# A change to a kernel

A Trainium2 kernel in raw Bass. Each change is traced through the code before it is run; then its result is given, and at the end why.

## The inputs

From the reference program:

~~~python
kernel_name = 'mk_seq_postln_d1_jaxref_r8_8416f4'
_drawn_inputs = setup_inputs
def setup_inputs(seed: int=0):
    np.random.seed(seed)
    _w = jnp.asarray
    def _L0_attn_setup():
        import jax, jax.numpy as jnp
        import numpy as np
        INFTY_APPROX = 1e+30
        ROTARY_BASE = 10000.0
        D_HEAD = 128
        def rope(x, base=ROTARY_BASE):
            *_, length, width = x.shape
            half = width // 2
            positions = jnp.arange(length)[:, None].astype(jnp.float32)
            ang_freqs = jnp.power(base, -jnp.arange(half) / half)[None, :]
            radians = positions * ang_freqs
            cos = jnp.cos(radians).astype(x.dtype)[None, None]
            sin = jnp.sin(radians).astype(x.dtype)[None, None]
            even, odd = jnp.split(x, 2, axis=-1)
            return jnp.concatenate([even * cos - odd * sin, even * sin + odd * cos], axis=-1)
        key = jax.random.key(seed)
        ks = jax.random.split(key, 5)
        B, T, M, H, D = (2, 256, 128, 8, D_HEAD)
        x = jax.random.normal(ks[0], (B, T, M), dtype=jnp.float32)
        scale = M ** (-0.5)
        wq = jax.random.normal(ks[1], (M, H, D), dtype=jnp.float32) * scale
        wk = jax.random.normal(ks[2], (M, H, D), dtype=jnp.float32) * scale
        wv = jax.random.normal(ks[3], (M, H, D), dtype=jnp.float32) * scale
        wo = jax.random.normal(ks[4], (H, D, M), dtype=jnp.float32) * scale
        return {'x': x, 'wq': wq, 'wk': wk, 'wv': wv, 'wo': wo}
    _L0_attn_in = _L0_attn_setup()
    def _L0_ffn_setup():
        import jax, jax.numpy as jnp
        import numpy as np
        EPS = 1e-12
        def rms_norm(t, gamma):
            n = jnp.maximum(jnp.linalg.norm(t, axis=-1, keepdims=True), EPS)
            scale = jnp.sqrt(jnp.asarray(t.shape[-1], t.dtype))
            return t / n * scale * gamma
        key = jax.random.key(seed)
        ks = jax.random.split(key, 4)
        b, s, d = (4, 512, 128)
        e, t = (8, 64)
        hidden = 4 * d
        return {'x': jax.random.normal(ks[0], (b, s, d), dtype=jnp.float32), 'gamma_x': jnp.ones((d,), dtype=jnp.float32), 'gamma_slot': jnp.ones((d,), dtype=jnp.float32), 'slot_embeds': jax.random.normal(ks[1], (e, t, d), dtype=jnp.float32), 'w1': jax.random.normal(ks[2], (d, hidden), dtype=jnp.float32) * (1.0 / np.sqrt(d)), 'w2': jax.random.normal(ks[3], (hidden, d), dtype=jnp.float32) * (1.0 / np.sqrt(hidden))}
    _L0_ffn_in = _L0_ffn_setup()
    _d = {'L0_attn_x': _L0_attn_in['x'], 'L0_attn_wq': _L0_attn_in['wq'], 'L0_attn_wk': _L0_attn_in['wk'], 'L0_attn_wv': _L0_attn_in['wv'], 'L0_attn_wo': _L0_attn_in['wo'], 'L0_ffn_gamma_x': _L0_ffn_in['gamma_x'], 'L0_ffn_gamma_slot': _L0_ffn_in['gamma_slot'], 'L0_ffn_slot_embeds': _L0_ffn_in['slot_embeds'], 'L0_ffn_w1': _L0_ffn_in['w1'], 'L0_ffn_w2': _L0_ffn_in['w2']}
    _x0 = _d['L0_attn_x']
    _d['L0_attn_x'] = jax.random.normal(jax.random.fold_in(jax.random.key(seed), 1), (8, 1024, 128), dtype=_x0.dtype)
    del _x0
    return _d
def setup_inputs(seed=0):
    import zlib
    import numpy as np
    out = dict(_drawn_inputs(seed))
    spreads = {'L0_ffn_gamma_x': (1.0, 0.2), 'L0_ffn_gamma_slot': (1.0, 0.2)}
    factors = {}
    for name, (base, spread) in spreads.items():
        noise = np.random.default_rng([zlib.crc32(name.encode()), seed]).standard_normal(out[name].shape)
        drawn = base * np.exp(spread * noise) if base else spread * noise
        out[name] = jnp.asarray(drawn.astype(out[name].dtype))
    for name, factor in factors.items():
        out[name] = (out[name] * factor).astype(out[name].dtype)
    return out
~~~

## The kernel

This version passes the check below. Parts that the changes do not touch are left out, as marked.

~~~python
from contextlib import ExitStack
import numpy as np
import concourse.bass as bass
from concourse import mybir
P = 128
BANK = 512
ALU = mybir.AluOpType
ACT = mybir.ActivationFunctionType
AX = mybir.AxisListType
F32 = mybir.dt.float32
F32R = mybir.dt.float32r
BF16 = mybir.dt.bfloat16
# ... lines 13 to 15 left out
WQ_HI, WQ_LO, WK_HI, WK_LO = range(4)
# ... lines 17 to 19 left out
    def sb(self, name, shape, dt):
        return self.ctx.enter_context(self.nc.sbuf_tensor(name, shape, dt))
    def ps(self, name, shape):
        return self.ctx.enter_context(self.nc.psum_tensor(name, shape, F32))
    def sem(self, name):
        return self.ctx.enter_context(self.nc.semaphore(name))
def matmul_split(pe, out, stat_hi, stat_lo, mov_hi, mov_lo, start, stop):
    pe.matmul(out, stat_hi, mov_hi, start=start, stop=False, skip_group_check=True)
    pe.matmul(out, stat_hi, mov_lo, start=False, stop=False, skip_group_check=True)
    return pe.matmul(out, stat_lo, mov_hi, start=False, stop=stop, skip_group_check=True)
def wait_apart(eng, sem, value, ticks):
    eng.wait_ge(sem, value)
    eng.sem_inc(ticks, 1)
def f32(ap):
    return ap.bitcast(F32)
class Kept:
    def __init__(self, s, H, T):
        self.w = s.sb("w_all", [P, H, 4, P], F32R)
        self.wvo = s.sb("wvo_all", [P, H, P], F32)
        self.x_rows = s.sb("x_rows", [P, T // P, P], F32)
        self.x_t = s.sb("x_t", [P, 2, T], F32R)
        self.x_whole = s.sb("x_whole", [P, T], F32)
def prepare_block(nc, x, wq, wk, wv, wo, kept):
    B, T, M = x.shape
    H = wq.shape[1]
    NT = T // P
    with ExitStack() as ctx:
# ... lines 47 to 51 left out
        ps_x = s.ps("ps_x", [P, T])
# ... lines 53 to 60 left out
        def _(sp):
# ... lines 62 to 65 left out
        def _(pool):
# ... lines 67 to 71 left out
        def _(act):
# ... lines 73 to 76 left out
            act.activation(kept.x_whole[:, :], ps_x[:, :], ACT.Copy).then_inc(x_copied, 1)
            act.wait_ge(x_copied, 1)
            act.activation(kept.x_t[:, 0, :], kept.x_whole[:, :], ACT.Copy).then_inc(x_hi, 1)
            act.wait_ge(wv_turned, 1)
            act.activation(wv_t[:, :, :], ps_w[:, 0, :].rearrange("p (h m) -> p h m", h=H),
                           ACT.Copy).then_inc(wv_copied, 1)
            act.wait_ge(wvo_made, 1)
            act.activation(kept.wvo[:, :, :], ps_w[:, 1, :].rearrange("p (h m) -> p h m", h=H),
                           ACT.Copy).then_inc(wvo_copied, 1)
        @block.vector
        def _(dve):
            for i, (hi, lo, scale) in enumerate(((WQ_HI, WQ_LO, 1.0 / P), (WK_HI, WK_LO, 1.0))):
                dve.wait_ge(w_landed[i], 16)
                raw = w_raw[:, i, :].rearrange("p (h d) -> p h d", h=H)
                dve.tensor_scalar(kept.w[:, :, hi, :], raw, scale, None, ALU.mult).then_inc(qk_split, 1)
                dve.wait_ge(qk_split, 2 * i + 1)
                dve.scalar_tensor_tensor(kept.w[:, :, lo, :], raw, scale, f32(kept.w[:, :, hi, :]),
                                         ALU.mult, ALU.subtract).then_inc(qk_split, 1)
                if i == 0:
                    dve.wait_ge(x_hi, 1)
                    dve.tensor_tensor(kept.x_t[:, 1, :], kept.x_whole[:, :], f32(kept.x_t[:, 0, :]),
                                      ALU.subtract).then_inc(x_lo, 1)
        @block.tensor
        def _(pe):
# ... lines 101 to 115 left out
def rope_tables(T, D):
    half = D // 2
    freq = np.power(np.float32(ROTARY_BASE), -np.arange(half, dtype=np.float32) / np.float32(half))
    ang = (np.arange(T, dtype=np.float32)[:, None] * freq.astype(np.float32)[None, :]).T
    cos, sin = np.cos(ang).astype(np.float32), np.sin(ang).astype(np.float32)
    return np.concatenate([cos, cos]), np.concatenate([-sin, sin])
SLOT_TILES = ((7,), (6,), (5,), (4,), (3, 2), (1, 0))
TILES = (7, 6, 5, 4, 3, 2, 1, 0)
TURN_BANKS = tuple(
    [(s, [(t, 0, 4)]) if half == 0 else (s, [(t, 4, t + 1)])
     for s, t in enumerate((7, 6, 5, 4)) for half in range(2)]
# ... lines 127 to 132 stand in the diff
SCORE_FILLS = (F_S7, F_S6, F_S5, F_S4, F_S32, F_S10)
def attention_block(nc, x, kept, rope_c, rope_s, y_t, B, H, T):
    NT = T // P
    D = P
    assert NT == 8 and H % 2 == 0
    width = {t: P * (t + 1) for t in TILES}
    p_at, at = {}, 0
    for t in TILES:
# ... lines 141 to 143 left out
    K_ALL, Q_FIRST, Q_REST = range(3)
    PARTS = ((1, slice(0, T)), (0, slice(6 * P, T)), (0, slice(0, 6 * P)))
    with ExitStack() as ctx:
        s = Scope(nc, ctx)
        rope = s.sb("rope", [P, 2, T], F32)
        w_in = [s.sb(f"w_in{i}", [P, 4, D], F32R) for i in range(2)]
        wvo_in = [s.sb(f"wvo_in{i}", [P, D], F32) for i in range(2)]
        x_in = [s.sb(f"x_in{i}", [P, 2, T], F32R) for i in range(2)]
# ... lines 152 to 161 stand in the diff
        inv = s.sb("inv", [P, 2, NT], F32)
        ident = s.sb("ident1", [P, P], F32)
        ident_b = s.sb("ident_b", [P, P], BF16)
        mask_b = s.sb("mask_b", [P, P], BF16)
        zeros_b = s.sb("zeros_b", [P, BANK], BF16)
        ps_slot = s.ps("ps_slot", [P, 2, T])
        ps_turn = s.ps("ps_turn", [P, 2, BANK])
        ps_y = s.ps("ps_y", [P, 2, BANK])
        consts, ticks = s.sem("consts"), s.sem("ticks")
        x_rows_landed, x_turned = s.sem("x_rows_landed"), s.sem("x_turned1")
        x_copied, x_hi, x_lo = s.sem("x_copied1"), s.sem("x_hi1"), s.sem("x_lo1")
        rope_landed = s.sem("rope_landed")
        w_landed = [s.sem(f"w_landed{i}") for i in range(2)]
        x_landed = [s.sem(f"x_landed_a{i}") for i in range(2)]
        filled = s.sem("filled")
        turned = s.sem("turned")
        pv_done = s.sem("pv_done")
# ... lines 179 to 186 stand in the diff
        exped = s.sem("exped")
        qk_raw, turn_copied = s.sem("qk_raw"), s.sem("turn_copied")
        y_copied, y_free = s.sem("y_copied"), s.sem("y_free")
        normed = s.sem("normed")
# ... lines 191 to 203 stand in the diff
        def _(sp):
            def load_w(head, par):
                sp.dma_start(f32(w_in[par][:, :, :]), f32(kept.w[:, head, :, :])).then_inc(w_landed[par], 16)
                sp.dma_start(wvo_in[par][:, :], kept.wvo[:, head, :]).then_inc(w_landed[par], 16)
            def load_x(par):
                sp.dma_start(f32(x_in[par][:, :, :]), f32(kept.x_t[:, :, :])).then_inc(x_landed[par], 16)
                sp.dma_start(xw_in[par][:, :], kept.x_whole[:, :]).then_inc(x_landed[par], 16)
            def load_x_rows(batch):
                sp.dma_start(kept.x_rows[:, :, :], x[batch, :, :].rearrange("(t p) m -> p t m", p=P))\
                  .then_inc(x_rows_landed, 16)
            def swap(which, raw_count):
                sp.wait_ge(qk_raw, raw_count)
                for half in range(2):
                    sp.dma_start(swapped[which][64 * half:64 * half + 64, :],
                                 unrot[which][64 - 64 * half:128 - 64 * half, :]).then_inc(swap_landed[which], 16)
            load_w(0, 0)
            load_x(0)
            sp.dma_start(rope[:, 0, :], rope_c).then_inc(rope_landed, 16)
            sp.dma_start(rope[:, 1, :], rope_s).then_inc(rope_landed, 16)
# ... lines 223 to 259 left out
        def _(pool):
            pool.memset(ident[:, :], 0.0).then_inc(consts, 1)
            pool.memset(ident_b[:, :], 0.0).then_inc(consts, 1)
            pool.memset(mask_b[:, :], 0.0).then_inc(consts, 1)
            pool.memset(zeros_b[:, :], 0.0).then_inc(consts, 1)
            pool.memset(y_out[:, :], 0.0).then_inc(y_free, 1)
            pool.wait_ge(consts, 4)
            for m in (ident, ident_b):
                pool.affine_select(out=m[:, :], in_=m[:, :], compare_op=ALU.not_equal, fill=1.0,
# ... lines 269 to 277 stand in the diff
                    tile = probs[:, p_at[t]:p_at[t] + width[t]]
# ... lines 279 to 291 stand in the diff
                norm(head_no + 1, 1 - par, 1)
            with pool.Fori(0, B) as b:
                wait_apart(pool, x_hi, b + 1, ticks)
                pool.tensor_tensor(kept.x_t[:, 1, :], kept.x_whole[:, :], f32(kept.x_t[:, 0, :]),
                                   ALU.subtract).then_inc(x_lo, 1)
                with pool.Fori(0, H // 2) as pair:
                    for par in range(2):
                        head(b * H + pair * 2 + par, par)
        @block.scalar
        def _(act):
            def exp(head_no, par, slot_no):
                for i, t in enumerate(SLOT_TILES[slot_no]):
                    c = stat_col[t]
                    act.wait_ge(maxed, head_no * NT + c + 1)
                    src = slot(SCORE_FILLS[slot_no], par)[:, i * BANK:i * BANK + width[t]]
                    last = act.activation(probs[:, p_at[t]:p_at[t] + width[t]], src, ACT.Exp,
                                          bias=neg_max[:, par, c:c + 1], accum_out=sums[:, par, c:c + 1])
                last.then_inc(exped, 1)
            def raw(which, fill_no, fill, par):
                act.wait_ge(filled, fill_no)
                act.activation(unrot[which][:, :], slot(fill, par), ACT.Copy).then_inc(qk_raw, 1)
# ... lines 313 to 319 stand in the diff
                    last = act.activation(dst, src, ACT.Copy)
                last.then_inc(turn_copied, 1)
            act.sem_inc(turn_copied, 2)
            act.sem_inc(y_copied, 1)
            raw(0, 1, 1, 0)
            raw(1, 2, 2, 0)
            split_hi(K_ALL, 0, 1)
            split_hi(Q_FIRST, 0, 1)
            split_hi(Q_REST, 0, 1)
            exp(0, 0, 0)
            exp(0, 0, 1)
            def head(head_no, par):
                nxt = 1 - par
                for part in (K_ALL, Q_FIRST, Q_REST):
                    act.wait_ge(lo_made[part], head_no + 1)
                raw(0, head_no * FILLS + F_Q, F_Q, par)
                raw(1, head_no * FILLS + F_K, F_K, par)
                copy_turn(head_no, par, 0)
                exp(head_no, par, 2)
                copy_turn(head_no, par, 1)
                copy_turn(head_no, par, 2)
                copy_turn(head_no, par, 3)
                exp(head_no, par, 3)
                copy_turn(head_no, par, 4)
                copy_turn(head_no, par, 5)
                copy_turn(head_no, par, 6)
                copy_turn(head_no, par, 7)
                exp(head_no, par, 4)
                split_hi(K_ALL, nxt, head_no + 2)
                exp(head_no, par, 5)
                split_hi(Q_FIRST, nxt, head_no + 2)
                copy_turn(head_no, par, 8)
                copy_turn(head_no, par, 9)
                copy_turn(head_no, par, 10)
                split_hi(Q_REST, nxt, head_no + 2)
                exp(head_no + 1, nxt, 0)
                exp(head_no + 1, nxt, 1)
            with act.Fori(0, B) as b:
                act.wait_ge(x_turned, b + 1)
                for par in range(2):
                    act.wait_ge(x_landed[par], b * (16 * H) + 32)
                for half in range(2):
                    act.activation(kept.x_whole[:, half * BANK:(half + 1) * BANK], ps_turn[:, half, :],
                                   ACT.Copy).then_inc(x_copied, 1)
                act.wait_ge(x_copied, b * 2 + 2)
                act.activation(kept.x_t[:, 0, :], kept.x_whole[:, :], ACT.Copy).then_inc(x_hi, 1)
# ... lines 366 to 370 left out
                act.activation(y_out[:, :].rearrange("p (g c) -> p g c", g=2), ps_y[:, :, :],
                               ACT.Copy).then_inc(y_copied, 1)
        @block.vector
        def _(dve):
            dve.wait_ge(rope_landed, 32)
            def rowmax(head_no, par, slot_no):
                fill = SCORE_FILLS[slot_no]
                dve.wait_ge(filled, head_no * FILLS + fill)
                for i, t in enumerate(SLOT_TILES[slot_no]):
                    c = stat_col[t]
                    dve.tensor_reduce(neg_max[:, par, c:c + 1], slot(fill, par)[:, i * BANK:i * BANK + width[t]],
                                      AX.X, ALU.max, negate=True).then_inc(maxed, 1)
            def invert(head_no, par, slot_no):
                dve.wait_ge(exped, head_no * 6 + slot_no + 1)
                c = stat_col[SLOT_TILES[slot_no][0]]
# ... lines 386 to 410 stand in the diff
                rowmax(head_no, par, 1)
                split_lo(Q_REST, par, head_no + 1)
                invert(head_no, par, 0)
                invert(head_no, par, 1)
            def copy_v(fill_no, fill, par, v_par):
# ... lines 416 to 422 stand in the diff
            copy_v(F_V0, F_V0, 0, 0)
            split_lo(K_ALL, 0, 1)
            split_lo(Q_FIRST, 0, 1)
# ... lines 426 to 445 stand in the diff
            with dve.Fori(0, B) as b:
                with dve.Fori(0, H // 2) as pair:
                    for par in range(2):
                        head(b * H + pair * 2 + par, par)
        @block.tensor
        def _(pe):
            pe.wait_ge(consts, 7)
            def project_qk(which, w_par, fill, par):
                hi, lo = ((WQ_HI, WQ_LO), (WK_HI, WK_LO))[which]
                for c in range(2):
                    cols = slice(c * BANK, (c + 1) * BANK)
                    last = matmul_split(pe, slot(fill, par)[:, cols], w_in[w_par][:, hi, :], w_in[w_par][:, lo, :],
                                        x_in[w_par][:, 0, cols], x_in[w_par][:, 1, cols], True, True)
                last.then_inc(filled, 1)
            def project_v(w_par, fill, par):
                for t in range(NT):
                    cols = slice(t * P, (t + 1) * P)
                    last = pe.matmul(slot(fill, par)[:, cols], xw_in[w_par][:, cols], wvo_in[w_par][:, :],
                                     start=True, stop=True)
                last.then_inc(filled, 1)
            def scores(of_par, slot_no, fill, par):
                q, k = qk[of_par]
                for i, t in enumerate(SLOT_TILES[slot_no]):
                    rows = slice(t * P, (t + 1) * P)
                    for c0 in range(0, width[t], BANK):
                        n = min(BANK, width[t] - c0)
                        out = slot(fill, par)[:, i * BANK + c0:i * BANK + c0 + n]
                        pe.matmul(out, q[:, 0, rows], k[:, 0, c0:c0 + n], start=True, stop=False,
                                  skip_group_check=True)
                        if c0 + n == width[t]:
                            pe.matmul(out[:, n - P:n], ident_b[:, :], mask_b[:, :], start=False, stop=False,
                                      skip_group_check=True)
                        pe.matmul(out, q[:, 0, rows], k[:, 1, c0:c0 + n], start=False, stop=False,
                                  skip_group_check=True)
                        last = pe.matmul(out, q[:, 1, rows], k[:, 0, c0:c0 + n], start=False, stop=True,
                                         skip_group_check=True)
                last.then_inc(filled, 1)
            def turn(b, head_no, par, slot_no):
                c = max(stat_col[t] for t in SLOT_TILES[slot_no])
                pe.wait_ge(normed, head_no * NT + c + 1)
                if slot_no == 0:
                    pe.wait_ge(x_copied, b * 2 + 2)
                for bank_no, (from_slot, parts) in enumerate(TURN_BANKS):
# ... lines 489 to 494 stand in the diff
                            last = pe.transpose(ps_turn[:, bank, at:at + P],
                                                probs[:, p_at[t] + j * P:p_at[t] + (j + 1) * P], ident[:, :])
                            at += P
# ... lines 498 to 505 stand in the diff
                for g in range(2):
                    pe.matmul(ps_y[:, g, :], zeros_b[:, 0:P], zeros_b[:, :], start=True, stop=False,
                              skip_group_check=True)
            pe.wait_ge(w_landed[0], 32)
            pe.wait_ge(x_landed[0], 32)
            project_qk(0, 0, 1, 0)
            project_qk(1, 0, 2, 0)
            pe.wait_ge(qk_raw, 1)
            project_v(0, F_V0, 0)
            pe.wait_ge(lo_made[K_ALL], 1)
            pe.wait_ge(lo_made[Q_FIRST], 1)
            scores(0, 0, F_S7, 0)
            pe.wait_ge(v_copied, 1)
            scores(0, 1, F_S6, 0)
            def head(b, head_no, par, inputs):
# ... lines 521 to 527 left out
                pe.wait_ge(qk_raw, head_no * 2 + 3)
# ... lines 529 to 531 left out
                pe.wait_ge(qk_raw, head_no * 2 + 4)
                scores(par, 3, F_S4, par)
                turn(b, head_no, par, 1)
                pe.wait_ge(exped, head_no * 6 + 3)
                project_v(nxt, F_V, par)
                turn(b, head_no, par, 2)
                pe.wait_ge(exped, head_no * 6 + 4)
                scores(par, 4, F_S32, par)
                turn(b, head_no, par, 3)
# ... lines 541 to 546 stand in the diff
                turn(b, head_no, par, 5)
                pe.wait_ge(lo_made[K_ALL], head_no + 2)
                pe.wait_ge(lo_made[Q_FIRST], head_no + 2)
                pe.wait_ge(exped, head_no * 6 + 5)
                scores(nxt, 0, F_S7_NEXT, par)
                pe.wait_ge(exped, head_no * 6 + 6)
                scores(nxt, 1, F_S6_NEXT, par)
                pe.wait_ge(turn_copied, head_no * NB_TURN + 2 + NB_TURN)
                weigh(par, 0, 0, 4).then_inc(pv_done, 1)
            with pe.Fori(0, B) as b:
                pe.wait_ge(x_rows_landed, b * 16 + 16)
                pe.wait_ge(turn_copied, b * (H * NB_TURN) + 2)
# ... lines 559 to 572 left out
F_ROWS = (F_D0, F_D1, F_D2, F_D3, F_C0, F_C1, F_C2, F_C3)
def ffn_block(nc, x, y_t, gamma_x, gamma_slot, slots, w1, w2, out):
    B, T, D = x.shape
    N = slots.shape[0] * slots.shape[1]
    F = w1.shape[1]
    NT, NC, FC = T // P, N // P, F // P
    assert D == P and N == BANK and F == BANK and NT == 8 and B % 2 == 0 and B >= 4
    with ExitStack() as ctx:
        s = Scope(nc, ctx)
        y_in = s.sb("y_in", [P, T], F32)
# ... lines 583 to 586 left out
        z_t = s.sb("z_t", [P, 2, T], F32R)
        rows_n = s.sb("rows_n", [P, 4, T], F32)
        rows_s = s.sb("rows_s", [P, 4, N], F32)
        disp = s.sb("disp", [P, NT, N], F32)
        comb = s.sb("comb", [P, 2, NC, T], F32R)
# ... lines 592 to 594 left out
        o_t = s.sb("o_t", [P, T], F32)
# ... lines 596 to 618 left out
        ps_slot = s.ps("ps_slot1", [P, 2, T])
        ps_turn = s.ps("ps_turn1", [P, 2, BANK])
        ps_acc = s.ps("ps_acc", [P, 2, BANK])
        w_landed, in_landed = s.sem("w_landed1"), s.sem("in_landed_f")
        consts, setup, se_norm = s.sem("consts1"), s.sem("setup"), s.sem("se_norm")
        ticks, dve_ticks = s.sem("ticks1"), s.sem("dve_ticks")
# ... lines 625 to 632 left out
        disp_dve, turn_lo, zt_lo = s.sem("disp_dve"), s.sem("turn_lo1"), s.sem("zt_lo")
# ... lines 634 to 642 left out
        def count(b, fill):
            return b * FFN_FILLS + (2 + fill)
        def row_tile(i, k):
            src = slot(F_ROWS[k])
            if i < 4:
                return src, rows_n[:, i, :]
            return src[:, (i % 2) * BANK:(i % 2 + 1) * BANK], rows_s[:, i % 4, :]
        def disp_view(bank_no):
            c, half = bank_no // 2, bank_no % 2
            return disp[:, 4 * half:4 * half + 4, c * P:(c + 1) * P]
        def comb_view(bank_no, part):
            t = bank_no - 8
            return comb[:, part, :, t * P:(t + 1) * P]
        def turn_src(bank_no):
            return ps_turn[:, bank_no % 2, :].rearrange("p (j c) -> p j c", c=P)
        block = ctx.enter_context(nc.Block())
        @block.sync
        def _(sp):
# ... lines 661 to 685 left out
        def _(pool):
# ... lines 687 to 695 left out
            def step(ins, base):
                Steps.at += 1
                ins.then_inc(ln_step, 1)
                wait_apart(pool, ln_step, base + Steps.at, ticks)
            def mean_rstd(which, base):
                step(pool.tensor_scalar(neg_mean[:, which, :], mv[:, which, :, 0], -1.0, 1.0, ALU.mult, ALU.mult), base)
                step(pool.tensor_scalar(power[:, which, :], mv[:, which, :, 1], LN_EPS, 1.0, ALU.add, ALU.mult), base)
                step(pool.tensor_tensor(rstd[:, which, :], power[:, which, :], minus_half[:, :], ALU.pow), base)
            def first_norm(stats_count, base):
                wait_apart(pool, stats_b, stats_count, ticks)
                mean_rstd(0, base)
                step(pool.tensor_tensor(rms[:, :], mv[:, 0, :, 1], rstd[:, 0, :], ALU.mult), base)
                step(pool.tensor_tensor(rms[:, :], rms[:, :], rstd[:, 0, :], ALU.mult), base)
                step(pool.tensor_scalar(rms[:, :], rms[:, :], 1e-24 / D, 1.0, ALU.max, ALU.mult), base)
                step(pool.tensor_tensor(rms[:, :], rms[:, :], minus_half[:, :], ALU.pow), base)
                pool.tensor_tensor(z_scale[:, :], rms[:, :], rstd[:, 0, :], ALU.mult).then_inc(norm1_known, 1)
            def second_norm(b, base):
                wait_apart(pool, stats2_b, b + 1, ticks)
                mean_rstd(1, base)
            def output_rows(b):
                wait_apart(pool, out_free, b * 16 + 1, ticks)
                for t in range(NT):
                    pool.tensor_scalar(out_row[:, t, :], res2[:, t, :], neg_mean[:, 1, t:t + 1],
                                       rstd[:, 1, t:t + 1], ALU.add, ALU.mult).then_inc(out_made, 1)
            def norm_rows(b, i):
                wait_apart(pool, inverted, b * 12 + i + 1, ticks)
                _, row = row_tile(i, 0)
                pool.tensor_scalar(row, row, inv[:, i:i + 1], 1.0, ALU.mult, ALU.mult).then_inc(normed, 1)
            pool.wait_ge(setup, NC)
            step(pool.tensor_scalar(rms[:, 0:NC], rms[:, 0:NC], 1e-24, 1.0, ALU.max, ALU.mult), 0)
            step(pool.tensor_tensor(rms[:, 0:NC], rms[:, 0:NC], minus_half[:, 0:NC], ALU.pow), 0)
            for c in range(NC):
                last = pool.tensor_scalar(se_row[:, c, :], se_raw[:, c, :], rms[:, c:c + 1], float(D) ** 0.5,
                                          ALU.mult, ALU.mult)
# ... lines 730 to 757 left out
        def _(act):
            def exp(b, k):
                for i in ROW_TILES[k]:
                    act.wait_ge(maxed, b * 12 + i + 1)
                    src, row = row_tile(i, k)
                    last = act.activation(row, src, ACT.Exp, bias=neg_max[:, i:i + 1], accum_out=sums[:, i:i + 1])
                last.then_inc(exped, 1)
            def wait_turned(b, bank_no):
                act.wait_ge(turned, b * 16 + (bank_no + 2))
            def copy_disp(b, bank_no):
                wait_turned(b, bank_no)
                act.activation(disp_view(bank_no), turn_src(bank_no), ACT.Copy).then_inc(disp_act, 1)
            def split_comb(b, step):
                for bank_no in (2 * step, 2 * step + 1):
                    wait_turned(b, bank_no)
                    act.activation(comb_view(bank_no, 0), turn_src(bank_no), ACT.Copy).then_inc(turn_hi, 1)
            def split_zt(fill_count, fill):
                act.wait_ge(filled, fill_count)
                act.activation(z_t[:, 0, :], slot(fill), ACT.Copy).then_inc(zt_hi, 1)
            def split_proc(b):
                act.wait_ge(proc_summed, b + 1)
                act.activation(proc[:, 0, :], ps_acc[:, 1, :], ACT.Copy).then_inc(proc_hi, 1)
            def copy_out(b, half):
                act.wait_ge(out_summed, b * 2 + (half + 1))
                act.activation(o_t[:, half * BANK:(half + 1) * BANK], ps_acc[:, half, :], ACT.Copy).then_inc(o_copied, 1)
            def gelu(b, fill, half):
                act.wait_ge(filled, count(b, fill))
                for i in range(2):
                    act.activation(hid[:, 2 * half + i, :], slot(fill)[:, i * BANK:(i + 1) * BANK],
                                   ACT.Gelu).then_inc(gelued, 1)
            split_zt(2, F_ZT)
            def batch(b, first, ahead):
                if not first:
                    split_proc(b - 1)
                exp(b, 0)
                exp(b, 1)
# ... lines 794 to 797 left out
                exp(b, 2)
                exp(b, 3)
# ... lines 800 to 803 left out
                exp(b, 4)
                exp(b, 5)
                split_comb(b, 4)
                exp(b, 6)
                split_comb(b, 5)
                exp(b, 7)
# ... lines 810 to 813 left out
                if ahead:
                    split_zt(count(b, F_ZT), F_ZT)
# ... lines 816 to 823 left out
        def _(dve):
            dve.wait_ge(w_landed, 80)
            for c in range(NC):
                dve.tensor_tensor_reduce(se_sq[:, c, :], se_raw[:, c, :], se_raw[:, c, :], 1.0, 0.0,
                                         ALU.mult, ALU.add, rms[:, c:c + 1]).then_inc(setup, 1)
            dve.tensor_tensor(gamma_both[:, :], gammas[:, 0:1], gammas[:, 1:2], ALU.mult).then_inc(setup, 1)
# ... lines 830 to 841 left out
            def row_stats(which, adds):
                src, added, tiles_done, done = ((res, added1, stats_a, stats_b), (res2, added2, stats2_a, stats2_b))[which]
                dve.wait_ge(added, adds)
                for t in range(NT):
                    last = dve.bn_stats(stats[:, which, t, :], src[:, t, :])
                last.then_inc(tiles_done, 1)
                wait_apart(dve, tiles_done, adds, dve_ticks)
                for t in range(NT):
                    last = dve.bn_aggr(mv[:, which, t, :], stats[:, which, t, :])
                last.then_inc(done, 1)
            def z_rows(par, adds):
                dve.wait_ge(norm1_known, adds)
                for t in range(NT):
                    last = dve.tensor_scalar(z_row[par][:, t, :], res[:, t, :], neg_mean[:, 0, t:t + 1],
                                             z_scale[:, t:t + 1], ALU.add, ALU.mult)
                last.then_inc(z_made, 1)
            def x1_rows(par, tiles):
                for t in tiles:
                    last = dve.tensor_scalar(x1[par][:, t, :], res[:, t, :], neg_mean[:, 0, t:t + 1],
                                             rstd[:, 0, t:t + 1], ALU.add, ALU.mult)
                last.then_inc(x1_made, 1)
            def split_zt(splits, fill):
                dve.wait_ge(zt_hi, splits)
                dve.tensor_tensor(z_t[:, 1, :], slot(fill), f32(z_t[:, 0, :]), ALU.subtract).then_inc(zt_lo, 1)
            def rowmax(b, k):
                dve.wait_ge(filled, count(b, F_ROWS[k]))
                for i in ROW_TILES[k]:
                    src, _ = row_tile(i, k)
                    dve.tensor_reduce(neg_max[:, i:i + 1], src, AX.X, ALU.max, negate=True).then_inc(maxed, 1)
            def invert(b, k):
                dve.wait_ge(exped, b * 8 + (k + 1))
                i, n = ROW_TILES[k][0], len(ROW_TILES[k])
                dve.reciprocal(inv[:, i:i + n], sums[:, i:i + n]).then_inc(inverted, n)
            def copy_disp(b, bank_no):
                dve.wait_ge(turned, b * 16 + (bank_no + 2))
                dve.tensor_copy(disp_view(bank_no), turn_src(bank_no)).then_inc(disp_dve, 1)
            def split_comb(b, step):
                for bank_no in (2 * step, 2 * step + 1):
                    dve.wait_ge(turn_hi, b * 8 + (bank_no - 8 + 1))
                    dve.tensor_tensor(comb_view(bank_no, 1), turn_src(bank_no), f32(comb_view(bank_no, 0)),
                                      ALU.subtract).then_inc(turn_lo, 1)
            def split_slot_in(b):
                dve.wait_ge(slots_summed, b + 1)
                dve.tensor_scalar(slot_in[:, 0, :], ps_acc[:, 0, :], gammas[:, 0:1], None,
                                  ALU.mult).then_inc(slot_in_hi, 1)
                dve.wait_ge(slot_in_hi, b + 1)
                dve.scalar_tensor_tensor(slot_in[:, 1, :], ps_acc[:, 0, :], gammas[:, 0:1],
                                         f32(slot_in[:, 0, :]), ALU.mult, ALU.subtract).then_inc(slot_in_lo, 1)
            def split_proc(b):
                dve.wait_ge(proc_hi, b + 1)
                dve.tensor_tensor(proc[:, 1, :], ps_acc[:, 1, :], f32(proc[:, 0, :]), ALU.subtract).then_inc(proc_lo, 1)
# ... lines 893 to 895 left out
            dve.tensor_tensor(w1_s[:, 1, :], w1_raw[:, :], f32(w1_s[:, 0, :]), ALU.subtract).then_inc(setup, 1)
            dve.wait_ge(turned, 1)
            dve.tensor_scalar(se_t[:, 0, :], ps_turn[:, 0, :], gamma_both[:, 0:1], None, ALU.mult).then_inc(setup, 1)
            dve.wait_ge(setup, NC + 4)
            dve.scalar_tensor_tensor(se_t[:, 1, :], ps_turn[:, 0, :], gamma_both[:, 0:1], f32(se_t[:, 0, :]),
                                     ALU.mult, ALU.subtract).then_inc(turn_lo, 1)
            dve.memset(neg_max[:, :], 0.0).then_inc(turn_lo, 1)
            dve.wait_ge(turn_lo, 2)
            z_rows(0, 1)
            split_zt(1, F_ZT)
            def batch(b, par, first, ahead):
                if not first:
                    split_proc(b - 1)
                rowmax(b, 0)
                rowmax(b, 1)
                invert(b, 0)
                x1_rows(par, range(NT // 2))
                invert(b, 1)
                x1_rows(par, range(NT // 2, NT))
                copy_disp(b, 1)
                rowmax(b, 2)
                copy_disp(b, 3)
                invert(b, 2)
                rowmax(b, 3)
                invert(b, 3)
# ... lines 921 to 923 left out
                if ahead:
                    add1(count(b, F_TOKENS), F_TOKENS, b + 2)
                copy_disp(b, 7)
                rowmax(b, 4)
                rowmax(b, 5)
                invert(b, 4)
                if ahead:
                    row_stats(0, b + 2)
                invert(b, 5)
# ... lines 933 to 935 left out
                rowmax(b, 6)
                invert(b, 6)
                split_slot_in(b)
                rowmax(b, 7)
                split_comb(b, 5)
                invert(b, 7)
# ... lines 942 to 956 left out
        def _(pe):
            pe.wait_ge(consts, 3)
            def transposes(dst, src, done):
                for t in range(NT):
                    last = pe.transpose(dst(t), src[:, t * P:(t + 1) * P], ident[:, :])
# ... lines 962 to 964 left out
            def rows(k):
                for i in ROW_TILES[k]:
                    dst, _ = row_tile(i, k)
                    if i < 4:
                        own = slice(i * P, (i + 1) * P)
                        for c in range(2):
                            cols = slice(c * BANK, (c + 1) * BANK)
                            last = matmul_split(pe, dst[:, cols], se_t[:, 0, own], se_t[:, 1, own],
                                                z_t[:, 0, cols], z_t[:, 1, cols], True, True)
                    else:
                        own = slice((i - 4) * P, (i - 3) * P)
                        last = matmul_split(pe, dst, z_t[:, 0, own], z_t[:, 1, own],
                                            se_t[:, 0, :], se_t[:, 1, :], True, True)
                last.then_inc(filled, 1)
            def turn(b, k):
                for bank_no in (2 * k, 2 * k + 1):
                    i, blocks = (k, bank_no % 2 * 4) if k < 4 else (bank_no - 4, 0)
                    pe.wait_ge(normed, b * 12 + (i + 1))
                    if bank_no < 2:
                        pe.wait_ge(turn_lo, b * 8 + (bank_no + 1))
                    elif bank_no < 10:
                        pe.wait_ge((disp_act, disp_dve)[bank_no % 2], b * 4 + bank_no // 2)
                    else:
                        pe.wait_ge(turn_lo, b * 8 + (bank_no - 10 + 3))
                    _, row = row_tile(i, k)
                    for j in range(4):
                        last = pe.transpose(ps_turn[:, bank_no % 2, j * P:(j + 1) * P],
# ... lines 992 to 998 left out
            def sum_out(half):
                cols = slice(half * BANK, (half + 1) * BANK)
                for c in range(NC):
                    own = slice(c * P, (c + 1) * P)
                    last = matmul_split(pe, ps_acc[:, half, :], proc[:, 0, own], proc[:, 1, own],
                                        comb[:, 0, c, cols], comb[:, 1, c, cols], c == 0, c == NC - 1)
                last.then_inc(out_summed, 1)
            def out_half(b, half):
                if half == 0:
                    pe.wait_ge(proc_lo, b + 1)
                    pe.wait_ge(turn_lo, b * 8 + 10)
# ... lines 1010 to 1013 left out
            def hidden(fill, half):
                for i in range(2):
                    own = slice((2 * half + i) * P, (2 * half + i + 1) * P)
                    last = matmul_split(pe, slot(fill)[:, i * BANK:(i + 1) * BANK], w1_s[:, 0, own], w1_s[:, 1, own],
# ... lines 1018 to 1030 left out
            def batch(b, par, first, ahead):
                pe.wait_ge(zt_lo, b + 1)
                if first:
                    pe.wait_ge(turn_lo, 2)
# ... lines 1035 to 1088 left out
                for n in range(NC):
                    own = slice(n * P, (n + 1) * P)
                    for c in range(FC):
                        last = pe.matmul(ps_acc[:, 1, own], hid[:, c, own], w2_in[:, c, :],
# ... lines 1093 to 1102 left out
def build(nc, x, wq, wk, wv, wo, gamma_x, gamma_slot, slots, w1, w2, rope_c, rope_s, out):
    B, T, M = x.shape
    H = wq.shape[1]
    y_t = nc.dram_tensor("y_t", (B, M, T), F32, kind="Internal").ap()
    with ExitStack() as ctx:
        kept = Kept(Scope(nc, ctx), H, T)
        prepare_block(nc, x, wq, wk, wv, wo, kept)
        attention_block(nc, x, kept, rope_c, rope_s, y_t, B, H, T)
# ... lines 1111 to 1126 left out
~~~

## The check

Each version is built for the chip and then run in the instruction-level simulator with its race detector on. The run must end, and the outputs must be finite and agree with the reference within bounds. A version can fail by a data race, a semaphore race, a deadlock, NaN or inf, wrong values, a read of memory that it has not written, or a refusal by the build. The simulator fills memory that was never written with NaN and refuses most reads of bytes that still belong to an earlier tile. The race detector takes semaphore waits and drains, with what follows from them, as order. Queue order serves between TensorE's matmuls and transposes, except in the row-tile case below; on another engine it does not order a compute instruction's write after an earlier compute instruction's read, whatever the distance. It also counts as data races, when nothing orders them, two engines on one PSUM bank and 32-partition quadrant, reads included; two matmuls from different row tiles of one tiling mode into one bank and quadrant; and two Pool instructions in which different Q7 cores both read or both write the same 16 partitions, the cores being counted from each operand's start partition. A wait on an engine's compute instruction covers its earlier compute instructions. Most reads of SBUF or PSUM bytes last written under another tensor's name are refused, padding included.

## Change 1, to the kernel above

~~~diff
--- before.py
+++ after.py
@@ -127,6 +127,7 @@
     + [(4, [(3, 0, 4)]), (4, [(2, 0, 3)]), (5, [(1, 0, 2), (0, 0, 1)])])
 NB_TURN = len(TURN_BANKS)
 BANKS_HIGH = 8
+SPLIT_BANKS = (0, 2, 4, 6)
 FILLS = 9
 F_V0 = 3
 F_S7, F_S6, F_Q, F_K, F_S5, F_S4, F_V, F_S32, F_S10, F_S7_NEXT, F_S6_NEXT = range(4, 15)
@@ -152,10 +153,14 @@
         xw_in = [s.sb(f"xw_in{i}", [P, T], F32) for i in range(2)]
         qk = [[s.sb(f"{n}{i}", [P, 2, T], F32R) for n in "qk"] for i in range(2)]
         v_in = [s.sb(f"v{i}", [P, T], F32) for i in range(2)]
+        v_low = s.sb("v_low", [P, 2, BANK], F32R)
         unrot = [s.sb(f"unrot_{n}", [P, T], F32) for n in "qk"]
+        rot = [s.sb(f"rot_{n}", [P, T], F32) for n in "qk"]
         swapped = [s.sb(f"swapped_{n}", [P, T], F32) for n in "qk"]
         probs = s.sb("probs", [P, at], F32)
-        pt = [s.sb("pt_low", [P, 4, BANK], F32), s.sb("pt_high", [P, 8, BANK], F32)]
+        pt_low = s.sb("pt_low", [P, 4, BANK], F32)
+        pt_split = s.sb("pt_split", [P, 2, 4, BANK], F32R)
+        pt_high = s.sb("pt_high", [P, 4, BANK], F32)
         y_out = s.sb("y_out", [P, T], F32)
         neg_max = s.sb("neg_max", [P, 2, NT], F32)
         sums = s.sb("sums", [P, 2, NT], F32)
@@ -179,8 +184,9 @@
         maxed = s.sem("maxed")
         inverted = s.sem("inverted")
         v_copied = s.sem("v_copied")
-        q_mul, k_cos = s.sem("q_mul"), s.sem("k_cos")
-        k_sin = s.sem("k_sin")
+        cos_made = [s.sem(f"cos_made_{n}") for n in "qk"]
+        sin_made = [s.sem(f"sin_made_{n}") for n in "qk"]
+        v_hi, v_lo, turn_lo = s.sem("v_hi"), s.sem("v_lo"), s.sem("turn_lo")
         rotated = [s.sem(f"rotated_{n}") for n in ("k", "q_first", "q_rest")]
         hi_made = [s.sem(f"hi_made_{n}") for n in ("k", "q_first", "q_rest")]
         lo_made = [s.sem(f"lo_made_{n}") for n in ("k", "q_first", "q_rest")]
@@ -191,13 +197,18 @@
         swap_landed = [s.sem(f"swap_landed_{n}") for n in "qk"]
         def slot(fill, par):
             return ps_slot[:, (fill + par * FILLS - 1) % 2, :]
-        def turn_views(bank_no, par):
+        def turn_views(bank_no, par, part=0):
             at = 0
             bank = (bank_no + par * NB_TURN) % 2
             for t, j0, j1 in TURN_BANKS[bank_no][1]:
                 c = (t % 4) * P
                 src = ps_turn[:, bank, at:at + (j1 - j0) * P].rearrange("p (j c) -> p j c", c=P)
-                yield pt[t // 4][:, j0:j1, c:c + P], src
+                if t < 4:
+                    yield pt_low[:, j0:j1, c:c + P], src
+                elif j0 == 0:
+                    yield pt_split[:, part, :, c:c + P], src
+                else:
+                    yield pt_high[:, j0 - 4:j1 - 4, c:c + P], src
                 at += (j1 - j0) * P
         block = ctx.enter_context(nc.Block())
         @block.sync
@@ -269,9 +280,10 @@
                                    base=0, pattern=[[-1, P]], channel_multiplier=1).then_inc(consts, 1)
             pool.affine_select(out=mask_b[:, :], in_=mask_b[:, :], compare_op=ALU.is_ge, fill=MASKED,
                                base=0, pattern=[[-1, P]], channel_multiplier=1).then_inc(consts, 1)
-            def mul_sin_k(count):
-                wait_apart(pool, swap_landed[1], count * 32, ticks)
-                pool.tensor_tensor(swapped[1][:, :], swapped[1][:, :], rope[:, 1, :], ALU.mult).then_inc(k_sin, 1)
+            def mul_sin(which, count):
+                wait_apart(pool, swap_landed[which], count * 32, ticks)
+                pool.tensor_tensor(swapped[which][:, :], swapped[which][:, :], rope[:, 1, :],
+                                   ALU.mult).then_inc(sin_made[which], 1)
             def norm(head_no, par, slot_no):
                 wait_apart(pool, inverted, head_no * 6 + slot_no + 1, ticks)
                 for t in SLOT_TILES[slot_no]:
@@ -279,13 +291,15 @@
                     pool.tensor_scalar(tile, tile, inv[:, par, stat_col[t]:stat_col[t] + 1], 1.0,
                                        ALU.mult, ALU.mult).then_inc(normed, 1)
             pool.wait_ge(rope_landed, 32)
-            mul_sin_k(1)
+            mul_sin(0, 1)
+            mul_sin(1, 1)
             norm(0, 0, 0)
             norm(0, 0, 1)
             def head(head_no, par):
                 norm(head_no, par, 2)
                 norm(head_no, par, 3)
-                mul_sin_k(head_no + 2)
+                mul_sin(0, head_no + 2)
+                mul_sin(1, head_no + 2)
                 norm(head_no, par, 4)
                 norm(head_no, par, 5)
                 norm(head_no + 1, 1 - par, 0)
@@ -313,7 +327,7 @@
             def split_hi(part, par, count):
                 act.wait_ge(rotated[part], count)
                 which, cols = PARTS[part]
-                act.activation(qk[par][which][:, 0, cols], unrot[which][:, cols], ACT.Copy).then_inc(hi_made[part], 1)
+                act.activation(qk[par][which][:, 0, cols], rot[which][:, cols], ACT.Copy).then_inc(hi_made[part], 1)
             def copy_turn(head_no, par, bank_no):
                 act.wait_ge(turned, head_no * NB_TURN + bank_no + 1)
                 for dst, src in turn_views(bank_no, par):
@@ -386,25 +400,30 @@
                 n = len(SLOT_TILES[slot_no])
                 dve.reciprocal(inv[:, par, c:c + n], sums[:, par, c:c + n]).then_inc(inverted, 1)
             def rotate_mul_cos(which, count):
-                dve.wait_ge(swap_landed[which], count * 32)
-                dve.tensor_tensor(unrot[which][:, :], unrot[which][:, :], rope[:, 0, :], ALU.mult)\
-                   .then_inc((q_mul, k_cos)[which], 1)
-            def rotate_mul_sin_q():
-                dve.tensor_tensor(swapped[0][:, :], swapped[0][:, :], rope[:, 1, :], ALU.mult).then_inc(q_mul, 1)
+                dve.wait_ge(qk_raw, count * 2 - 1 + which)
+                dve.tensor_tensor(rot[which][:, :], unrot[which][:, :], rope[:, 0, :], ALU.mult)\
+                   .then_inc(cos_made[which], 1)
             def rotate_add(part, count):
-                if part == K_ALL:
-                    dve.wait_ge(k_cos, count)
-                    dve.wait_ge(k_sin, count)
-                else:
-                    dve.wait_ge(q_mul, count * 2)
                 which, cols = PARTS[part]
-                dve.tensor_tensor(unrot[which][:, cols], unrot[which][:, cols], swapped[which][:, cols],
+                dve.wait_ge(cos_made[which], count)
+                dve.wait_ge(sin_made[which], count)
+                dve.tensor_tensor(rot[which][:, cols], rot[which][:, cols], swapped[which][:, cols],
                                   ALU.add).then_inc(rotated[part], 1)
             def split_lo(part, par, count):
                 dve.wait_ge(hi_made[part], count)
                 which, cols = PARTS[part]
-                dve.tensor_tensor(qk[par][which][:, 1, cols], unrot[which][:, cols], f32(qk[par][which][:, 0, cols]),
+                dve.tensor_tensor(qk[par][which][:, 1, cols], rot[which][:, cols], f32(qk[par][which][:, 0, cols]),
                                   ALU.subtract).then_inc(lo_made[part], 1)
+            def split_v(head_no, par):
+                dve.wait_ge(v_copied, head_no + 1)
+                dve.tensor_copy(v_low[:, 0, :], v_in[par][:, 0:BANK]).then_inc(v_hi, 1)
+                dve.wait_ge(v_hi, head_no + 1)
+                dve.tensor_tensor(v_low[:, 1, :], v_in[par][:, 0:BANK], f32(v_low[:, 0, :]),
+                                  ALU.subtract).then_inc(v_lo, 1)
+            def split_turn(head_no, par, bank_no):
+                dve.wait_ge(turn_copied, head_no * NB_TURN + (bank_no + 3))
+                for (hi, src), (lo, _) in zip(turn_views(bank_no, par, 0), turn_views(bank_no, par, 1)):
+                    dve.tensor_tensor(lo, src, f32(hi), ALU.subtract).then_inc(turn_lo, 1)
             def first_tiles(head_no, par):
                 rotate_add(Q_REST, head_no + 1)
                 rowmax(head_no, par, 0)
@@ -416,7 +435,6 @@
                 dve.wait_ge(filled, fill_no)
                 dve.tensor_copy(v_in[v_par][:, :], slot(fill, par)).then_inc(v_copied, 1)
             rotate_mul_cos(0, 1)
-            rotate_mul_sin_q()
             rotate_mul_cos(1, 1)
             rotate_add(K_ALL, 1)
             rotate_add(Q_FIRST, 1)
@@ -426,20 +444,24 @@
             first_tiles(0, 0)
             def head(head_no, par):
                 nxt = 1 - par
+                split_v(head_no, par)
+                rotate_mul_cos(0, head_no + 2)
                 rowmax(head_no, par, 2)
+                rotate_mul_cos(1, head_no + 2)
                 invert(head_no, par, 2)
                 rowmax(head_no, par, 3)
-                rotate_mul_cos(0, head_no + 2)
+                split_turn(head_no, par, 0)
                 invert(head_no, par, 3)
-                rotate_mul_sin_q()
+                split_turn(head_no, par, 2)
                 copy_v(head_no * FILLS + F_V, F_V, par, nxt)
                 rowmax(head_no, par, 4)
-                rotate_mul_cos(1, head_no + 2)
+                split_turn(head_no, par, 4)
                 invert(head_no, par, 4)
+                rowmax(head_no, par, 5)
+                split_turn(head_no, par, 6)
+                invert(head_no, par, 5)
                 rotate_add(K_ALL, head_no + 2)
-                rowmax(head_no, par, 5)
                 rotate_add(Q_FIRST, head_no + 2)
-                invert(head_no, par, 5)
                 split_lo(K_ALL, nxt, head_no + 2)
                 split_lo(Q_FIRST, nxt, head_no + 2)
                 first_tiles(head_no + 1, nxt)
@@ -489,6 +511,8 @@
                     if from_slot != slot_no:
                         continue
                     pe.wait_ge(turn_copied, head_no * NB_TURN + bank_no + 1)
+                    if bank_no - 2 in SPLIT_BANKS:
+                        pe.wait_ge(turn_lo, head_no * 4 + bank_no // 2)
                     bank, at = (bank_no + par * NB_TURN) % 2, 0
                     for t, j0, j1 in parts:
                         for j in range(j0, j1):
@@ -498,8 +522,14 @@
                     last.then_inc(turned, 1)
             def weigh(par, g, j_first, j_end):
                 for j in range(j_first, j_end):
+                    own = slice(j * P, (j + 1) * P)
+                    if g == 1 and j < 4:
+                        last = matmul_split(pe, ps_y[:, g, :], v_low[:, 0, own], v_low[:, 1, own],
+                                            pt_split[:, 0, j, :], pt_split[:, 1, j, :], False, False)
+                        continue
                     c0 = max(0, j - 4 * g) * P
-                    last = pe.matmul(ps_y[:, g, c0:BANK], v_in[par][:, j * P:(j + 1) * P], pt[g][:, j, c0:BANK],
+                    probs_t = pt_high[:, j - 4, c0:BANK] if g else pt_low[:, j, c0:BANK]
+                    last = pe.matmul(ps_y[:, g, c0:BANK], v_in[par][:, own], probs_t,
                                      start=False, stop=False, skip_group_check=True)
                 return last
             def zero_y():
@@ -541,6 +571,8 @@
                 pe.wait_ge(v_copied, head_no + 2)
                 scores(par, 5, F_S10, par)
                 pe.wait_ge(turn_copied, head_no * NB_TURN + 2 + BANKS_HIGH)
+                pe.wait_ge(turn_lo, head_no * 4 + 4)
+                pe.wait_ge(v_lo, head_no + 1)
                 weigh(par, 1, 0, 4)
                 turn(b, head_no, par, 4)
                 weigh(par, 1, 4, 8)
~~~

### Trace

1. Hunks in order.
 - Constants: adds `SPLIT_BANKS = (0, 2, 4, 6)`.
 - Buffers: adds `v_low`, `rot`, `pt_low`, `pt_split`, `pt_high`; drops `pt`.
 - Semaphores: drops `q_mul`, `k_cos`, `k_sin`; adds `cos_made`, `sin_made`, `v_hi`, `v_lo`, `turn_lo`.
 - `turn_views`: takes a `part`, routes tiles to three buffers.
 - Pool: `mul_sin` for q and k, on `swapped`.
 - ACT: `split_hi` reads `rot`.
 - DVE: cos products go to `rot`; `rotate_add` has new waits; adds `split_v` and `split_turn`; reorders `head`.
 - PE: `turn` waits on `turn_lo`; `weigh` uses `matmul_split` for g=1, j<4; two waits before `weigh(par, 1, 0, 4)`.

2. Space per partition. Kept is 16384+4096+4096+8192+4096 = 36864. The attention block: rope 8192, w_in 4096, wvo_in 1024, x_in 16384, xw_in 8192, qk 32768, v_in 8192, v_low 4096, unrot 8192, rot 8192, swapped 8192, probs 18432 (36 blocks of 512), pt_low 8192, pt_split 16384, pt_high 8192, y_out 4096, small ones about 2240. That is about 165056, and 201920 with Kept. The Trainium skill's SBUF page gives about 208 KiB usable, which is 212992, so roughly 11 KB remain.

3. Are all bytes read by `weigh` written first? Bank 0 is `(7, 0, 4)`, 2 is `(6, 0, 4)`, 4 is `(5, 0, 4)`, 6 is `(4, 0, 4)`. Each has j0 == 0, so all four j and all four column blocks of `pt_split` get a hi part from ACT and a lo part from DVE. `pt_high` at j=4 holds t=4..7 (c0=0), at j=5 t=5..7 (c0=128), which matches the `c0` formula. `v_low` covers columns 0..511, j<4. Coverage is complete.

4. Counts. `turn_copied` starts at 2, so the copy of bank n in head h brings it to 11h+n+3, which `split_turn` waits for. `turn_lo` rises once per split bank: bank 0 gives 4h+1, and PE's bank 2 waits for `head_no * 4 + bank_no // 2` = 4h+1; bank 8 waits for 4h+4, given by bank 6. Both sides agree. Bank 0 of the next head follows bank 9 in the same PSUM bank (parity 11 is odd), which is not split.

5. PSUM conflict: could DVE read a turn bank while ACT reads it? `split_turn` waits until ACT's copy of that bank is done, and PE refills it only after `turn_lo`, so ACT's next read of it comes later still. No overlap.

6. Overwriting `rot` and `v_low`. `rotate_mul_cos(0, h+2)` waits for `qk_raw` 2h+3. ACT raises that only after `act.wait_ge(lo_made[part], head_no + 1)` for all parts, so the old reads of `rot` by ACT and DVE are over. `raw` overwrites `unrot` after the same waits, which also cover the swap DMA through `sin_made`. `v_low` in head h+1 is written after `rowmax` of F_S7_NEXT, a fill that PE issues after `weigh(par, 1, 0, 4)`; the wait on it covers the earlier matmuls. These are ordered.

7. Liveness, head 0 (h=0), following DVE's queue. `split_v` waits on `v_copied` 1, done. `rotate_mul_cos(0, 2)` needs `qk_raw` 3, which ACT gives in `raw(0, ...)`. `rowmax(2)` needs the S5 fill, after `qk_raw` 3. `rotate_mul_cos(1, 2)` needs `qk_raw` 4. `invert(2)` needs `exped` 3, which follows `copy_turn` 0. PE's placement of `turn(b, head_no, par, 0)` is in lines left out, but its printed needs come from work placed before head 0. `rowmax(3)` needs S4, which PE issues before `turn` 1.

8. Does PE's new wait in `turn` 1 (`turn_lo` 1) close a circle? `split_turn(0)` precedes `invert(3)` on DVE and needs only `copy_turn` 0. Then banks 2 and 3 turn, ACT copies them, runs `exp(3)`, and `invert(3)` passes. `split_turn(2)` frees bank 4. `copy_v` needs F_V, which PE issues before `turn` 2. `rowmax(4)` needs S32, after `turn` 2, whose `turn_lo` 2 is already given. `split_turn(4)` frees bank 6, ACT copies banks 5 to 7 and runs `exp(4)`, giving `exped` 5, and `invert(4)` passes. Progress holds so far.

9. The tail of DVE's head is now `rowmax(5)`, `split_turn(6)`, `invert(head_no, par, 5)`, then `rotate_add(K_ALL, head_no + 2)`. `rowmax(5)` needs S10, which PE reaches after `turn` 3 and `v_copied` 2. `split_turn(6)` needs `copy_turn` 6. Both pass. `invert(5)` executes `dve.wait_ge(exped, head_no * 6 + slot_no + 1)`, which is `exped` ≥ 6.

10. Who gives `exped` 6? The prologue's `exp(0, 0, 0)` and `exp(0, 0, 1)` give 2; in head 0 `exp` 2, 3 and 4 give 5; only `exp(head_no, par, 5)` gives 6. On ACT the unchanged order is `exp(head_no, par, 4)`, `split_hi(K_ALL, nxt, head_no + 2)`, `exp(head_no, par, 5)`. `split_hi` begins with `act.wait_ge(rotated[part], count)`, with count 2 for K_ALL.

11. Who raises `rotated[K_ALL]` to 2? The prologue's `rotate_add(K_ALL, 1)` gives 1. The second increment is `rotate_add(K_ALL, head_no + 2)` in head 0, now behind `invert(5)` on the same DVE queue. ACT waits for DVE's `rotate_add`; DVE's `invert(5)` waits for ACT's `exp(5)`, which stands behind that wait. Before the change, `rotate_add(K_ALL, ...)` preceded `rowmax(5)`, and `invert(5)` came after it, so no such circle existed.

12. Can anything break it? The skill's PSUM page calls the ScalarE and VectorE queues strict FIFO, so neither engine passes a blocked wait. No other printed line increments `exped` or `rotated`. PE then stops in `turn` 5, on `normed`, and Pool stops in `norm(head_no, par, 5)`, on `inverted`.

13. Remaining places. `matmul_split` with F32R operands and start False adds to the zeroed `ps_y` bank like its neighbours. `mul_sin(0, ...)` before `mul_sin(1, ...)` follows the order of `raw`.

14. Weighing: buffers, counts and reuse close. The circle between `invert(5)` on DVE and `split_hi(K_ALL)` on ACT is met in the first head on every schedule. No data or semaphore race was found earlier. The forecast is a hang in head 0.

Verdict before the run: it deadlocks (chance of passing: 3 in 100).

### Result

The version deadlocked.

~~~text
DeadlockException: Deadlock detected!
simulate(): machine quiescent with 7 timeline(s) still parked — deadlock:
  Core 0: DVE waits for ACT, ACT waits for DVE.
  The program has branches, so an instruction said to be still to come may never run.
  Core 0: DVE is stuck at I-1076 (Reciprocal, kernel.py:401): exped (Sem149) is 5 and must be >= 6. ACT I-756 (Activation, kernel.py:321) adds 1 on each pass of its loop, and ACT is stuck in that loop at I-800; 11 more instructions would add to it.
  Core 0: ACT is stuck at I-800 (Activation, kernel.py:330): rotated_k (Sem140) is 1 and must be >= 2. DVE I-1079 (TensorTensor, kernel.py:410) would add 1, but comes 2 instructions after I-1076, where DVE is stuck; 1 more instruction would add to it.
  Core 0: PL is stuck at I-614 (EventSemaphore, just before kernel.py:291): inverted (Sem131) is 5 and must be >= 6. DVE I-1028 (Reciprocal, kernel.py:401) adds 1 on each pass of its loop, and DVE is stuck in that loop at I-1076; 11 more instructions would add to it.
  Core 0: SP is stuck at I-4417 (FusedRegOps, just before kernel.py:217): filled (Sem127) is 12 and must be >= 14. PE I-1323 (Matmult, kernel.py:29) adds 1 on each pass of its loop, and PE is stuck in that loop at I-1515; 17 more instructions would add to it.
  Core 0: PE is stuck at I-1515 (RegisterAlu, just before kernel.py:519): normed (Sem154) is 6 and must be >= 8. PL I-589 (TensorScalarPtr, kernel.py:291) adds 1 on each pass of its loop, and PL is stuck in that loop at I-614; 15 more instructions would add to it.
~~~

## Trying a fix

Steps 9 to 11 found this fault. DVE's `invert(head_no, par, 5)` wants `exped` 6 and has 5; ACT's `split_hi(K_ALL, ...)` wants `rotated_k` 2 and has 1. A repair must put `rotate_add(K_ALL, head_no + 2)` before `invert` 5; after `split_turn` 6 disturbs least.

~~~diff
--- before.py
+++ after.py
@@ -460,6 +460,6 @@
                 rowmax(head_no, par, 5)
                 split_turn(head_no, par, 6)
+                rotate_add(K_ALL, head_no + 2)
                 invert(head_no, par, 5)
-                rotate_add(K_ALL, head_no + 2)
                 rotate_add(Q_FIRST, head_no + 2)
                 split_lo(K_ALL, nxt, head_no + 2)
~~~

`rotate_add(K_ALL, ...)` needs only `cos_made` and `sin_made`; Pool is already past both `mul_sin` calls, as `normed` 6 shows. ACT then reaches `exp` 5, whose row maxima are already made, and `invert` 5 passes. `Q_FIRST` may stay behind it, because ACT wants that part only after `exp` 5. Counts and space are unchanged. The remaining risk is a race or wrong value in later heads that the hang hid; the printed orderings close, so a pass is likely. Chance of passing: 88 in 100.

The patched version passed the check.

The run confirms that moving `rotate_add(K_ALL, head_no + 2)` ahead of `invert(head_no, par, 5)` cures the deadlock, and that no fault hidden behind it fails this check; the patched version was not run on a chip. It adds no wait, and keeps all of the change but this one position in the Vector order. The slot before `rowmax(head_no, par, 5)`, where the original had the call, would also break the cycle (not run). The try's "must" is too strict: moving ACT's `exp(head_no, par, 5)` ahead of `split_hi(K_ALL, nxt, head_no + 2)` would break the same cycle with the Vector order left as changed.

## Why change 1 failed

The deciding rule comes from the code's waits plus the statement of the Trainium skill's PSUM page that ScalarE and VectorE queues are strict FIFO: a signal that stands behind a blocked wait on its own queue is not given until that wait passes, and here each of the two waits needs the signal behind the other. The original was protected because `rotate_add(K_ALL, ...)` came before `invert(head_no, par, 5)`.

On a chip. It would hang too: the skill's page on hangs lists unsatisfiable semaphore waits as a cause.

The trace in hindsight. Steps 9 to 12 decided it and hold. The space sum recounts to 165056 and 201920, leaving about 10,900 bytes.

Step 7 leaned on left-out lines for the S5 fill and for `turn(b, head_no, par, 0)`. The first result settles that head 0 got past both, since `filled` reached 12, the S10 fill. The patched version, with these buffers and waits unchanged, supports the closings of steps 3 to 6 for the check, not for a chip. No second fault showed.

To carry over. When a change reorders waiting and signalling work on one in-order engine queue, list for each signal that now stands behind other waits than before, whether the signal or the wait was moved, which other engine waits for it, and check that what now stands before it does not need work behind that wait.
